# Moving the two weight-only products (landmark/output mix and publish/expand) earlier, into the upper halves of PSUM banks 6 and 7

A Trainium2 kernel in raw Bass, reviewed for correctness before it was run.

## The reference

~~~python
import numpy as np
import jax
import jax.numpy as jnp
def _softmax(x, axis=-1):
    return jax.nn.softmax(x, axis=axis)
def _gelu(x):
    return jax.nn.gelu(x, approximate=True)
def _silu(x):
    return jax.nn.silu(x)
def _sigmoid(x):
    return jax.nn.sigmoid(x)
def _layernorm(x, axis=-1, eps=1e-05):
    m = jnp.mean(x, axis=axis, keepdims=True)
    v = jnp.var(x, axis=axis, keepdims=True)
    return (x - m) / jnp.sqrt(v + eps)
def _scatter_add(tgt, idx, src, axis=0):
    return tgt.at[idx].add(src)
def _segment_sum(src, seg, n):
    return jax.ops.segment_sum(src, seg, n)
kernel_name = 'mk_vit_tower_d1_tok_img1024_r4_d2c3ae'
def setup_inputs(seed: int=0):
    np.random.seed(seed)
    _w = jnp.asarray
    def _rec_inputs():
        import jax
        import jax.numpy as jnp
        _rk = jax.random.key(seed)
        x = -0.000222058 + 0.999998 * jax.random.normal(jax.random.fold_in(_rk, 1), (16, 3, 96, 96), jnp.float32)
        return x
    x = _rec_inputs()
    def _L0_tok_setup():
        import jax, jax.numpy as jnp
        import numpy as np
        P = 16
        C = 3
        D = 256
        def _patchify(x, p):
            B, Cc, H, W = x.shape
            gh, gw = (H // p, W // p)
            x = x.reshape(B, Cc, gh, p, gw, p)
            x = x.transpose(0, 2, 4, 1, 3, 5)
            return x.reshape(B, gh * gw, Cc * p * p)
        key = jax.random.key(seed)
        k1, k2, k3, k4, k5 = jax.random.split(key, 5)
        patch_dim = C * P * P
        s1 = 1.0 / np.sqrt(patch_dim)
        s2 = 1.0 / np.sqrt(D)
        return {'x': jax.random.normal(k1, (32, C, 128, 128), dtype=jnp.float32), 'W1': jax.random.uniform(k2, (patch_dim, D), jnp.float32, -s1, s1), 'b1': jax.random.uniform(k3, (D,), jnp.float32, -s1, s1), 'W2': jax.random.uniform(k4, (D, D), jnp.float32, -s2, s2), 'b2': jax.random.uniform(k5, (D,), jnp.float32, -s2, s2)}
    _L0_tok_all = _L0_tok_setup()
    _L0_tok_in = {k: v for k, v in _L0_tok_all.items() if k in ('W1', 'b1', 'W2', 'b2')}
    del _L0_tok_all
    def _L0_attn_setup():
        import jax, jax.numpy as jnp
        import numpy as np
        import math
        B, S, D = (4, 512, 256)
        H, DEG, DH, BUS, SLOTS = (8, 4, 32, 128, 64)
        EPS = 1.1920929e-07
        def _rms(x, w):
            return x * jax.lax.rsqrt(jnp.mean(x * x, axis=-1, keepdims=True) + EPS) * w
        key = jax.random.key(seed)
        ks = jax.random.split(key, 20)
        g = lambda k, shape, s=0.02: jax.random.normal(k, shape, jnp.float32) * s
        return {'x': jax.random.normal(ks[0], (B, S, D), jnp.float32), 'w_norm_in': jnp.ones((D,), jnp.float32), 'w_norm_out': jnp.ones((D,), jnp.float32), 'router_w1': g(ks[1], (D, D // 2)), 'router_w2': g(ks[2], (D // 2, 3)), 'router_b2': jnp.full((3,), 0.5, jnp.float32), 'ttt_w1': g(ks[3], (D, D // 4)), 'ttt_b1': jnp.zeros((D // 4,), jnp.float32), 'ttt_w2': g(ks[4], (D // 4, H * DEG)), 'ttt_b2': jnp.zeros((H * DEG,), jnp.float32), 'lambdas': jnp.array([0.9995, 0.9995, 0.997, 0.997, 0.995, 0.995, 0.97, 0.95], jnp.float32), 'slr_wq1': g(ks[5], (D, DH)), 'slr_wq2': g(ks[6], (D, DH)), 'slr_wk1': g(ks[7], (D, DH)), 'slr_wk2': g(ks[8], (D, DH)), 'slr_wv': g(ks[9], (D, DH)), 'slr_wo': g(ks[10], (DH, D)), 'slr_lam': jnp.array(0.5, jnp.float32), 'landmarks': g(ks[11], (SLOTS, D), 0.5), 'mix_w': g(ks[12], (2 * D, D)), 'bus_compress': g(ks[13], (D, BUS)), 'bus_expand': g(ks[14], (BUS, D)), 'bus_publish': g(ks[15], (BUS, BUS))}
    _L0_attn_all = _L0_attn_setup()
    _L0_attn_in = {k: v for k, v in _L0_attn_all.items() if k in ('w_norm_in', 'w_norm_out', 'router_w1', 'router_w2', 'router_b2', 'ttt_w1', 'ttt_b1', 'ttt_w2', 'ttt_b2', 'lambdas', 'slr_wq1', 'slr_wq2', 'slr_wk1', 'slr_wk2', 'slr_wv', 'slr_wo', 'slr_lam', 'landmarks', 'mix_w', 'bus_compress', 'bus_expand', 'bus_publish')}
    del _L0_attn_all
    def _L0_ffn_setup():
        import jax, jax.numpy as jnp
        import numpy as np
        import math
        BETA = 0.9
        THRESHOLD = 1.0
        NUM_STEPS = 5
        ALPHA = 2.0
        @jax.custom_vjp
        def spike_fn(u):
            return (u > 0).astype(u.dtype)
        def _spike_fwd(u):
            return (spike_fn(u), u)
        def _spike_bwd(u, g):
            s = jnp.pi / 2.0 * ALPHA * u
            return (g * (ALPHA / 2.0) / (1.0 + s * s),)
        spike_fn.defvjp(_spike_fwd, _spike_bwd)
        key = jax.random.key(seed)
        k1, k2, k3 = jax.random.split(key, 3)
        n_embd = 256
        x = jax.random.normal(k1, (4, 512, n_embd), dtype=jnp.float32)
        W_fc = jax.random.normal(k2, (4 * n_embd, n_embd), dtype=jnp.float32) / math.sqrt(n_embd)
        W_proj = jax.random.normal(k3, (n_embd, 4 * n_embd), dtype=jnp.float32) / math.sqrt(4 * n_embd)
        return {'x': x, 'W_fc': W_fc, 'W_proj': W_proj}
    _L0_ffn_all = _L0_ffn_setup()
    _L0_ffn_in = {k: v for k, v in _L0_ffn_all.items() if k in ('W_fc', 'W_proj')}
    del _L0_ffn_all
    return {'x': x, 'L0_tok_W1': _L0_tok_in['W1'], 'L0_tok_b1': _L0_tok_in['b1'], 'L0_tok_W2': _L0_tok_in['W2'], 'L0_tok_b2': _L0_tok_in['b2'], 'L0_attn_w_norm_in': _L0_attn_in['w_norm_in'], 'L0_attn_w_norm_out': _L0_attn_in['w_norm_out'], 'L0_attn_router_w1': _L0_attn_in['router_w1'], 'L0_attn_router_w2': _L0_attn_in['router_w2'], 'L0_attn_router_b2': _L0_attn_in['router_b2'], 'L0_attn_ttt_w1': _L0_attn_in['ttt_w1'], 'L0_attn_ttt_b1': _L0_attn_in['ttt_b1'], 'L0_attn_ttt_w2': _L0_attn_in['ttt_w2'], 'L0_attn_ttt_b2': _L0_attn_in['ttt_b2'], 'L0_attn_lambdas': _L0_attn_in['lambdas'], 'L0_attn_slr_wq1': _L0_attn_in['slr_wq1'], 'L0_attn_slr_wq2': _L0_attn_in['slr_wq2'], 'L0_attn_slr_wk1': _L0_attn_in['slr_wk1'], 'L0_attn_slr_wk2': _L0_attn_in['slr_wk2'], 'L0_attn_slr_wv': _L0_attn_in['slr_wv'], 'L0_attn_slr_wo': _L0_attn_in['slr_wo'], 'L0_attn_slr_lam': _L0_attn_in['slr_lam'], 'L0_attn_landmarks': _L0_attn_in['landmarks'], 'L0_attn_mix_w': _L0_attn_in['mix_w'], 'L0_attn_bus_compress': _L0_attn_in['bus_compress'], 'L0_attn_bus_expand': _L0_attn_in['bus_expand'], 'L0_attn_bus_publish': _L0_attn_in['bus_publish'], 'L0_ffn_W_fc': _L0_ffn_in['W_fc'], 'L0_ffn_W_proj': _L0_ffn_in['W_proj']}
def reference(x, L0_tok_W1, L0_tok_b1, L0_tok_W2, L0_tok_b2, L0_attn_w_norm_in, L0_attn_w_norm_out, L0_attn_router_w1, L0_attn_router_w2, L0_attn_router_b2, L0_attn_ttt_w1, L0_attn_ttt_b1, L0_attn_ttt_w2, L0_attn_ttt_b2, L0_attn_lambdas, L0_attn_slr_wq1, L0_attn_slr_wq2, L0_attn_slr_wk1, L0_attn_slr_wk2, L0_attn_slr_wv, L0_attn_slr_wo, L0_attn_slr_lam, L0_attn_landmarks, L0_attn_mix_w, L0_attn_bus_compress, L0_attn_bus_expand, L0_attn_bus_publish, L0_ffn_W_fc, L0_ffn_W_proj):
    import jax
    import jax.numpy as jnp
    def _L0_tok_ref(x, W1, b1, W2, b2):
        import jax, jax.numpy as jnp
        import numpy as np
        P = 16
        C = 3
        D = 256
        def _patchify(x, p):
            B, Cc, H, W = x.shape
            gh, gw = (H // p, W // p)
            x = x.reshape(B, Cc, gh, p, gw, p)
            x = x.transpose(0, 2, 4, 1, 3, 5)
            return x.reshape(B, gh * gw, Cc * p * p)
        patches = _patchify(x, P)
        h = jax.nn.silu(jnp.einsum('blk,kd->bld', patches, W1) + b1)
        return jnp.einsum('bld,de->ble', h, W2) + b2
    def _L0_attn_ref(x, w_norm_in, w_norm_out, router_w1, router_w2, router_b2, ttt_w1, ttt_b1, ttt_w2, ttt_b2, lambdas, slr_wq1, slr_wq2, slr_wk1, slr_wk2, slr_wv, slr_wo, slr_lam, landmarks, mix_w, bus_compress, bus_expand, bus_publish):
        import jax, jax.numpy as jnp
        import numpy as np
        import math
        B, S, D = (4, 512, 256)
        H, DEG, DH, BUS, SLOTS = (8, 4, 32, 128, 64)
        EPS = 1.1920929e-07
        def _rms(x, w):
            return x * jax.lax.rsqrt(jnp.mean(x * x, axis=-1, keepdims=True) + EPS) * w
        b, s, d = x.shape
        hd = d // H
        residual = x
        xn = _rms(x, w_norm_in)
        route_in = xn.mean(axis=1)
        logits = jax.nn.silu(route_in @ router_w1) @ router_w2 + router_b2
        probs = jax.nn.softmax(logits, axis=-1)
        p_medium, p_full = (probs[:, 1], probs[:, 2])
        ttt = (jax.nn.silu(route_in @ ttt_w1 + ttt_b1) @ ttt_w2 + ttt_b2).reshape(b, H, DEG)
        ttt_scale = 0.1 * jnp.tanh(ttt)
        xh = xn.reshape(b, s, H, hd).transpose(1, 0, 2, 3)
        lam = lambdas[None, :, None]
        def ema_step(state, xt):
            state = lam * state + (1.0 - lam) * xt
            return (state, state)
        _, ys = jax.lax.scan(ema_step, jnp.zeros((b, H, hd), x.dtype), xh)
        ssm_out = ys.transpose(1, 0, 2, 3).reshape(b, s, d)
        q1, q2 = (xn @ slr_wq1, xn @ slr_wq2)
        k1, k2 = (xn @ slr_wk1, xn @ slr_wk2)
        v = xn @ slr_wv
        sc = 1.0 / math.sqrt(DH)
        a1 = jax.nn.softmax(jnp.einsum('bqd,bkd->bqk', q1, k1) * sc, axis=-1)
        a2 = jax.nn.softmax(jnp.einsum('bqd,bkd->bqk', q2, k2) * sc, axis=-1)
        ctx = jnp.einsum('bqk,bkd->bqd', a1 - slr_lam * a2, v)
        slr_out = ctx @ slr_wo
        mixed = ssm_out + (p_medium + p_full)[:, None, None] * slr_out
        qy = xn[:, -1:, :]
        kk = jnp.broadcast_to(landmarks[None], (b, SLOTS, d))
        attn = jax.nn.softmax(jnp.einsum('bqd,bkd->bqk', qy, kk) / math.sqrt(d), axis=-1)
        arc_ctx = jnp.einsum('bqk,bkd->bqd', attn, kk)
        mixed = mixed.at[:, -1:, :].add(p_full[:, None, None] * arc_ctx)
        out = jnp.concatenate([mixed, xn], axis=-1) @ mix_w
        out = residual + _rms(out, w_norm_out)
        summary = out.mean(axis=1, keepdims=True) @ bus_compress
        published = summary @ bus_publish
        aw = jax.nn.softmax(jnp.einsum('bqd,bkd->bqk', summary, published) / math.sqrt(BUS), axis=-1)
        context = jnp.einsum('bqk,bkd->bqd', aw, published)
        out = out + 0.1 * (context @ bus_expand)
        return out
    def _L0_ffn_ref(x, W_fc, W_proj):
        import jax, jax.numpy as jnp
        import numpy as np
        import math
        BETA = 0.9
        THRESHOLD = 1.0
        NUM_STEPS = 5
        ALPHA = 2.0
        @jax.custom_vjp
        def spike_fn(u):
            return (u > 0).astype(u.dtype)
        def _spike_fwd(u):
            return (spike_fn(u), u)
        def _spike_bwd(u, g):
            s = jnp.pi / 2.0 * ALPHA * u
            return (g * (ALPHA / 2.0) / (1.0 + s * s),)
        spike_fn.defvjp(_spike_fwd, _spike_bwd)
        h = jnp.square(jax.nn.relu(jnp.einsum('bsd,fd->bsf', x, W_fc)))
        y = jnp.einsum('bsf,df->bsd', h, W_proj)
        def step(mem, _):
            reset = jax.lax.stop_gradient(spike_fn(mem - THRESHOLD))
            mem_new = BETA * mem + y - reset * THRESHOLD
            spk = spike_fn(mem_new - THRESHOLD)
            return (mem_new, spk)
        mem0 = jnp.zeros_like(y)
        _, spks = jax.lax.scan(step, mem0, None, length=NUM_STEPS)
        return jnp.sum(spks, axis=0) / NUM_STEPS
    h = _L0_tok_ref(x, L0_tok_W1, L0_tok_b1, L0_tok_W2, L0_tok_b2)
    h = h + _L0_attn_ref(_layernorm(h, axis=-1), L0_attn_w_norm_in, L0_attn_w_norm_out, L0_attn_router_w1, L0_attn_router_w2, L0_attn_router_b2, L0_attn_ttt_w1, L0_attn_ttt_b1, L0_attn_ttt_w2, L0_attn_ttt_b2, L0_attn_lambdas, L0_attn_slr_wq1, L0_attn_slr_wq2, L0_attn_slr_wk1, L0_attn_slr_wk2, L0_attn_slr_wv, L0_attn_slr_wo, L0_attn_slr_lam, L0_attn_landmarks, L0_attn_mix_w, L0_attn_bus_compress, L0_attn_bus_expand, L0_attn_bus_publish)
    h = h + _L0_ffn_ref(_layernorm(h, axis=-1), L0_ffn_W_fc, L0_ffn_W_proj)
    return h
_drawn_inputs = setup_inputs
def setup_inputs(seed=0):
    import zlib
    import numpy as np
    out = dict(_drawn_inputs(seed))
    spreads = {'L0_attn_w_norm_in': (1.0, 0.2),
     'L0_attn_w_norm_out': (1.0, 0.2),
     'L0_attn_router_b2': (0.5, 0.6),
     'L0_attn_ttt_b1': (0.0, 0.1),
     'L0_attn_ttt_b2': (0.0, 0.1)}
    factors = {'L0_attn_router_w1': 8.0,
     'L0_attn_router_w2': 8.0,
     'L0_attn_slr_wq1': 8.0,
     'L0_attn_slr_wq2': 8.0,
     'L0_attn_slr_wk1': 8.0,
     'L0_attn_slr_wk2': 8.0,
     'L0_attn_slr_wv': 8.0,
     'L0_attn_slr_wo': 8.0,
     'L0_attn_landmarks': 8.0,
     'L0_attn_bus_compress': 8.0,
     'L0_attn_bus_expand': 8.0,
     'L0_attn_bus_publish': 8.0}
    for name, (base, spread) in spreads.items():
        noise = np.random.default_rng([zlib.crc32(name.encode()), seed]).standard_normal(out[name].shape)
        drawn = base * np.exp(spread * noise) if base else spread * noise
        out[name] = jnp.asarray(drawn.astype(out[name].dtype))
    for name, factor in factors.items():
        out[name] = (out[name] * factor).astype(out[name].dtype)
    return out
~~~

## The kernel before

This version passed the check below.

Parts that the change does not touch are left out, as marked.

~~~python
from contextlib import ExitStack
import numpy as np
import concourse.bass as bass
from concourse import mybir
ALU = mybir.AluOpType
ACT = mybir.ActivationFunctionType
F32 = mybir.dt.float32
F32R = mybir.dt.float32r
AX = mybir.AxisListType
P = 128
D = 256
DF = D // P
B = 16
GRID = 6
S = GRID * GRID
T = B * S
PATCH = 16
KP = 3 * PATCH * PATCH // P
DH = 32
SLOTS = 64
BUS = 128
F = 1024
MF = F // P
PAIR = 2 * S
NPAIR = B // 2
HALF = 64
HEADS = 8
EPS_LN = 1e-5
EPS_RMS = 1.1920929e-07
BETA, THRESHOLD, NUM_STEPS = 0.9, 1.0, 5
G_IMAGES = (10, 6)
G_TILES = (3, 2)
G_FIRST = (0, G_IMAGES[0])
G_TOKENS = tuple(n * S for n in G_IMAGES)
G_AT = (0, G_TOKENS[0])
NG = len(G_IMAGES)
NB = max(G_IMAGES)
NT = sum(G_TILES)
GT = max(G_TOKENS)
TILES = [(g, G_AT[g] + j * (G_TOKENS[g] // G_TILES[g]), G_TOKENS[g] // G_TILES[g])
         for g in range(NG) for j in range(G_TILES[g])]
TILES_OF = [[t for t, tile in enumerate(TILES) if tile[0] == g] for g in range(NG)]
PAIRS_OF = [range(G_FIRST[g] // 2, (G_FIRST[g] + G_IMAGES[g]) // 2) for g in range(NG)]
NBUF = 3
FILL = (3, 1, 3, 2)
WARM = 9
WC = 512
W2_AT, B2_AT = 0, DF * D
PACK_A = B2_AT + D
VEC = 3 * DF + 3 + 1
QK_AT = 0
V_AT = QK_AT + DF * P
R1_AT = V_AT + DF * DH
LW_AT = R1_AT + DF * P
R2_AT = LW_AT + DF * (SLOTS + DH)
WO_AT = R2_AT + 3
PACK_B = WO_AT + D
BUS_AT = 2 * DF * D
PACK_C = BUS_AT + D + BUS + D
PACK_F = DF * F
PACK_P = MF * D
# ... lines 62 to 83 left out
def build(nc, v_d, pw0_d, pw1_d, a_d, b_d, c_d, f_d, p_d, out_d):
    thresholds = spike_thresholds()
    ctx = ExitStack()
    with ctx:
        def sb(name, shape, dtype=F32):
            return ctx.enter_context(nc.sbuf_tensor(name, shape, dtype))
        def sem(name):
            return ctx.enter_context(nc.semaphore(name))
        W0 = D + G_TOKENS[0]
        PW = KP * (D + T)
# ... lines 94 to 117 left out
        rw1 = wb[:, R1_AT:LW_AT].rearrange("p (k n) -> p k n", k=DF)
        lmwo = wb[:, LW_AT:R2_AT].rearrange("p (k n) -> p k n", k=DF)
        rw2 = wb[:, R2_AT:WO_AT]
        w_out = wb[:, WO_AT:PACK_B]
        mix = wc[:, 0:BUS_AT].rearrange("p (k n) -> p k n", k=2 * DF)
        compress_t = wc[:, BUS_AT:BUS_AT + D]
        publish_t = wc[:, BUS_AT + D:BUS_AT + D + BUS]
        expand = wc[:, BUS_AT + D + BUS:PACK_C]
        ident = sb("ident", [P, P])
        image_sum = sb("image_sum", [P, NT, B])
# ... lines 128 to 148 left out
        out2 = sb("out2", [P, NT, D])
        lmwo_mix = sb("lmwo_mix", [SLOTS + DH, D])
        pub_exp = sb("pub_exp", [BUS, D])
        bus_w = sb("bus_w", [P, DF, D])
        Q_AT = [G_AT[g] + g * (HALF - S) for g in range(NG)]
        qs = sb("qs", [2 * DH, T + NG * (HALF - S)])
        ks = sb("ks", [2 * DH, T])
        vs = sb("vs", [PAIR, NPAIR, DH])
        route = sb("route", [P, DF, B])
        rhid, rexp, rden, rrec = (sb(n, [P, B]) for n in ("rhid", "rexp", "rden", "rrec"))
# ... lines 159 to 170 left out
        ssum = sb("ssum", [P, 2, NPAIR])
        srec = sb("srec", [P, 2, NPAIR])
        sfac = sb("sfac", [P, NPAIR])
        sp = sb("sp", [P, 2, NPAIR, S])
        probs = sb("probs", [P, NPAIR, PAIR])
        probs_t = sb("probs_t", [PAIR, NPAIR, PAIR])
        arc_m = sb("arc_m", [NB, NG])
        arc_b = sb("arc_b", [NB, NG])
        arc_e = sb("arc_e", [NB, NG, SLOTS])
        arc_s = sb("arc_s", [NB, NG])
        arc_r = sb("arc_r", [NB, NG])
        arc_p = sb("arc_p", [NB, NG, SLOTS])
        comb = sb("comb", [SLOTS + DH, T])
        ssm = sb("ssm", [P, DF, T])
        sqj = sb("sqj", [P, D])
        ssq = sb("ssq", [P, NT])
        rve = sb("rve", [P, NT])
        rr = sb("rr", [P, NT])
        rms = sb("rms", [P, NT, D])
        h1p = sb("h1p", [P, NT, D])
        mean = sb("mean", [P, NG, DF, NB])
        row = sb("row", [NB, NG, D])
        h1 = h1p
        stats2 = sb("stats2", [P, NT, 6])
        mv2 = sb("mv2", [P, NT, 2])
        ve2 = sb("ve2", [P, NT])
        rs2 = sb("rs2", [P, NT])
        yhat = rms
        f_hi, f_lo = sb("f_hi", [P, DF, T], F32R), sb("f_lo", [P, DF, T], F32R)
        relu = sb("relu", [P, NBUF, GT])
        square = sb("square", [P, NBUF, GT])
        count, result = xhat, a
        bank = [ctx.enter_context(nc.psum_tensor(f"bank{i}", [P, 512], F32)) for i in range(8)]
        def ps_z(g, m):
            return bank[2 * g + m][:, 0:G_TOKENS[g]]
        XT_BANKS = [6, 0, 4, 0, 0]
        H_BANKS = [4, 5, 4, 2, 3]
        def ps_h(t):
            return bank[H_BANKS[t]][:, 0:D]
        def ps_xt(t, f):
            if t in TILES_OF[0]:
                return bank[XT_BANKS[t] + f][:, 0:P]
            return bank[XT_BANKS[t]][:, f * P:(f + 1) * P]
        ps_qk = [bank[0][:, 0:n] for n in G_TOKENS]
        ps_v = [bank[1][0:PAIR, 0:len(js) * DH] for js in PAIRS_OF]
        ps_lw = bank[4][0:SLOTS + DH, 0:D]
        ps_pe = bank[1][:, 0:D]
        ps_bus = bank[1][:, :].rearrange("p (f n) -> p f n", f=DF)
        def ps_s(g, i):
            n = len(PAIRS_OF[g])
            return bank[6 + i][:, 0:n * S].rearrange("p (j k) -> p j k", j=n)
        def images_of(g):
            return slice(G_FIRST[g], G_FIRST[g] + G_IMAGES[g])
        def ps_hid(g):
            return bank[5][:, 0:B][:, images_of(g)]
        def ps_lg(g):
            return bank[5][:, B:4 * B].rearrange("p (j b) -> p j b", j=3)[:, :, images_of(g)]
        def ps_arc(g):
            return bank[4][0:G_IMAGES[g], 0:SLOTS]
        def ps_arct(g):
            return bank[4][0:SLOTS, SLOTS:SLOTS + G_IMAGES[g]]
        PT = [[(0, PAIRS_OF[0][0:3]), (1, PAIRS_OF[0][3:])], [(1, PAIRS_OF[1])]]
        def ps_pt(b, n):
            return bank[b][0:PAIR, 0:n * P].rearrange("p (j q) -> p j q", j=n)
        def ps_c(g):
            return bank[(7, 5)[g]][SLOTS:SLOTS + DH, 0:G_TOKENS[g]]
        O_AT = [(2, 0), (2, D), (3, 0), (6, 0), (6, D)]
        Y_PARTS = [(0, 0, D, 4), (1, 0, D, 5), (2, 0, D, 6), (3, 0, D, 7), (4, 0, D, 4)]
        X_BANKS = [2, 0, 3, 6, 7]
        YT_BANKS = [7, 4, 5, 1, 0]
        FC_BANKS = [0, 2, 3]
        def ps_o(t):
            b_, at = O_AT[t]
            return bank[b_][:, at:at + D]
        def ps_x(t):
            return bank[X_BANKS[t]][:, 0:D]
        def ps_m(g, f):
            return bank[5][:, f * NB:f * NB + G_IMAGES[g]]
        def ps_row(g):
            return bank[5][0:G_IMAGES[g], D:2 * D]
        def ps_yt(t):
            return bank[YT_BANKS[t]][:, 0:D].rearrange("p (f n) -> p f n", f=DF)
        def ps_f(i):
            return bank[FC_BANKS[i % len(FC_BANKS)]][:, 0:G_TOKENS[i // MF]]
        def ps_y(i):
            t, _, cols, b_ = Y_PARTS[i]
            return bank[b_][0:TILES[t][2], 0:cols]
        names = """v_in warm_ready out2_ready row_ready row_taken a_in b_in c_in f_in p_in const_zero const_ready pad_ready lam_ready mixs_ready
        rw2b_ready w1lo_ready pwhi_ready pwlo_ready wfhi_ready wflo_ready wphi_ready wplo_ready
        z_ready hidden_ready h_ready h0_ready stats_ready mv_ready ve_ready rs_ready nm_ready
        xhat_ready a_ready xt_ready xt_act xt_dve lw_ready pe_ready bus_ready lw_taken
        pe_taken bus_taken qk_ready q_taken k_taken v_ready v_taken route_ready r_ready
        rexp_ready rden_ready rrec_ready rhid_ready lg_ready lg_added lg_max lg_shift lg_exp lg_sum lg_gsum lg_rec gate_ready
        pfull_ready s_ready smax_ready sh_ready se_ready ssum_ready srec_ready sfac_ready neg_ready
        sp_ready probs_ready pt_ready pt_taken c_ready c_taken arc_ready arcm_ready arcb_ready
        arce_ready arcr_ready arcp_ready arct_ready arc_taken ssm_ready o_ready ssq_ready rve_ready
        rr_ready rms_ready h1p_ready m_ready mean_ready x_ready h1_ready
# ... lines 268 to 279 left out
        def _(sp_):
# ... lines 281 to 283 left out
            for h in range(2):
                sp_.dma_start(pw[:, G1 + h * n:G1 + (h + 1) * n], pw1_d[:, h * n:(h + 1) * n]).then_inc(pw1_in[h], 16)
                if h == 0:
                    sp_.dma_start(wa[:, :], a_d).then_inc(s["a_in"], 16)
            sp_.dma_start(wb[:, :], b_d).then_inc(s["b_in"], 16)
            sp_.dma_start(wc[:, :], c_d).then_inc(s["c_in"], 16)
            sp_.wait_ge(s["w1lo_ready"], KP)
            sp_.wait_ge(s["pwlo_ready"], KP + 2)
            sp_.dma_start(wf[:, :], f_d).then_inc(s["f_in"], 16)
            sp_.dma_start(wp[:, :], p_d).then_inc(s["p_in"], 16)
            for i, (t, c0, cols, _) in enumerate(Y_PARTS):
                _, t0, n = TILES[t]
                sp_.wait_ge(s["result_ready"], i + 1)
                sp_.dma_start(out_d[t0:t0 + n, c0:c0 + cols], result[0:n, t, c0:c0 + cols]).then_inc(s["out_sem"], 16)
            sp_.wait_ge(s["out_sem"], 16 * len(Y_PARTS))
        @block.gpsimd
        def _(pool):
# ... lines 301 to 335 left out
            g_.memset(probs[:, :, :], 0.0).then_inc(s["pad_ready"], 1)
            g_.memset(comb[0:SLOTS, :], 0.0).then_inc(s["pad_ready"], 1)
            for g in range(NG):
                at = Q_AT[g] + G_TOKENS[g]
# ... lines 340 to 381 left out
            for t in TILES_OF[0]:
                ln_power(t)
            pool.wait_ge(s["b_in"], 16)
            for j in range(3):
                g_.tensor_copy(rw2_b[:, j, :], rw2[:, j:j + 1].to_broadcast([P, P])).then_inc(s["rw2b_ready"], 1)
            pool.wait_ge(s["c_in"], 16)
            pool.wait_ge(s["lam_ready"], 2 * DF + 1)
            for f in range(DF):
# ... lines 390 to 424 left out
        def _(act):
            e = nc.scalar
            act.dma_start(vec[:, :], v_d).then_inc(s["v_in"], 16)
            act.wait_ge(s["warm_ready"], 2)
            e.activation(loaded[:, 0:1], loaded[:, 1:2], ACT.Silu)
            for k in range(KP):
                act.wait_ge(pw0_in[k], 16)
                e.activation(pw_hi[:, k * W0:(k + 1) * W0], pw[:, k * W0:(k + 1) * W0],
                             ACT.Copy).then_inc(s["pwhi_ready"], 1)
            n1 = K1 * G_TOKENS[1]
            for h in range(2):
                act.wait_ge(pw1_in[h], 16)
                e.activation(pw_hi[:, G1 + h * n1:G1 + (h + 1) * n1], pw[:, G1 + h * n1:G1 + (h + 1) * n1],
                             ACT.Copy).then_inc(s["pwhi_ready"], 1)
            def silu(g):
                for m in range(DF):
                    act.wait_ge(s["z_ready"], g * DF + m + 1)
                    e.activation(hidden[:, m, group_span(g)], ps_z(g, m), ACT.Silu,
                                 bias=b1[:, m:m + 1]).then_inc(s["hidden_ready"], 1)
            def normed(t):
                n = TILES[t][2]
                act.wait_ge(s["nm_ready"], t + 1)
                e.activation(xhat[0:n, t, :], h0[0:n, t, :], ACT.Identity, bias=nm[0:n, t, 1:2],
                             scale=rs[0:n, t, 1:2]).then_inc(s["xhat_ready"], 1)
# ... lines 449 to 452 left out
            def take_xt(t):
                _, t0, n = TILES[t]
                act.wait_ge(s["xt_ready"], t + 1)
                for f in range(1 if t in TILES_OF[0] else DF):
                    last = e.activation(xT[:, f, t0:t0 + n], ps_xt(t, f)[:, 0:n], ACT.Copy,
                                        scale=w_in[:, f:f + 1])
                last.then_inc(s["xt_act"], 1)
            def take_q(g):
                act.wait_ge(s["qk_ready"], g + 1)
                e.activation(qs[:, Q_AT[g]:Q_AT[g] + G_TOKENS[g]], ps_qk[g][0:2 * DH, :], ACT.Copy,
                             scale=float(DH) ** -0.5).then_inc(s["q_taken"], 1)
            def take_v(g):
                act.wait_ge(s["v_ready"], g + 1)
                j0, n = PAIRS_OF[g][0], len(PAIRS_OF[g])
                e.activation(vs[:, j0:j0 + n, :].rearrange("p j d -> p (j d)"), ps_v[g],
                             ACT.Copy).then_inc(s["v_taken"], 1)
            def router_hidden(g):
                act.wait_ge(s["r_ready"], g + 1)
                e.activation(rexp[:, images_of(g)], ps_hid(g), ACT.Exp, scale=-1.0 / S).then_inc(s["rexp_ready"], 1)
            def exps(g):
                j0, n = PAIRS_OF[g][0], len(PAIRS_OF[g])
                act.wait_ge(s["sh_ready"], g + 1)
                e.activation(se[:, :, j0:j0 + n, :], sh[:, :, j0:j0 + n, :], ACT.Exp).then_inc(s["se_ready"], 1)
            def exp_router(g):
                act.wait_ge(s["lg_shift"], g + 1)
                e.activation(lge[:, images_of(g), :], lgd[:, images_of(g), :], ACT.Exp).then_inc(s["lg_exp"], 1)
            def exp_arc(g):
                nb = G_IMAGES[g]
                act.wait_ge(s["arcb_ready"], g + 1)
                e.activation(arc_e[0:nb, g, :], ps_arc(g), ACT.Exp, bias=arc_b[0:nb, g:g + 1],
                             scale=float(D) ** -0.5, accum_out=arc_s[0:nb, g:g + 1]).then_inc(s["arce_ready"], 1)
            def take_probs(n_, g, part):
                act.wait_ge(s["pt_ready"], n_ + 1)
                b_, js = PT[g][part]
                e.activation(probs_t[:, js[0]:js[0] + len(js), :].rearrange("k j (i q) -> k j i q", i=2),
                             ps_pt(b_, len(js)).rearrange("k j (i q) -> k j i q", i=2)[:, :, :, 0:S],
                             ACT.Copy).then_inc(s["pt_taken"], 1)
            def squares(t):
                n = TILES[t][2]
                act.wait_ge(s["o_ready"], [1, 1, 2, 3, 3][t])
                if t >= 1:
                    act.wait_ge(s["ssq_ready"], t)
                e.activation(sqj[0:n, :], ps_o(t)[0:n, :], ACT.Square, scale=float(D) ** -0.5,
                             accum_out=ssq[0:n, t:t + 1]).then_inc(s["ssq_ready"], 1)
            def take_row(g):
                nb = G_IMAGES[g]
                act.wait_ge(s["row_ready"], g + 1)
                e.activation(row[0:nb, g, :], ps_row(g), ACT.Copy).then_inc(s["row_taken"], 1)
            def take_h1(t):
                n = TILES[t][2]
                act.wait_ge(s["x_ready"], t + 1)
                e.activation(h1[0:n, t, :], ps_x(t)[0:n, :], ACT.Copy).then_inc(s["h1_ready"], 1)
            def f_high(t):
                _, t0, n = TILES[t]
                act.wait_ge(s["yt_ready"], t + 1)
                e.activation(f_hi[:, :, t0:t0 + n], ps_yt(t)[:, :, 0:n], ACT.Copy).then_inc(s["fhi_ready"], 1)
            def high_part(w, hi, c, ready):
                at = slice(c * WC, (c + 1) * WC)
                e.activation(hi[:, at], w[:, at], ACT.Copy).then_inc(ready, 1)
            def relu_of(i):
                g = i // MF
                act.wait_ge(s["fc_ready"], i + 1)
                if i >= NBUF:
                    act.wait_ge(s["square_ready"], i - NBUF + 1)
                e.activation(relu[:, i % NBUF, 0:G_TOKENS[g]], ps_f(i), ACT.Relu).then_inc(s["relu_ready"], 1)
            def hid_high(i):
                g, m = divmod(i, MF)
                act.wait_ge(s["relu_ready"], i + 1)
                e.activation(hid_hi[:, m, group_span(g)], relu[:, i % NBUF, 0:G_TOKENS[g]],
                             ACT.Square).then_inc(s["hidhi_ready"], 1)
            act.wait_ge(s["v_in"], 16)
            silu(0)
            for t in TILES_OF[0]:
                normed(t)
            for t in TILES_OF[0]:
                take_xt(t)
            silu(1)
            e.activation(loaded[:, 0:1], loaded[:, 1:2], ACT.Exp)
            take_q(0)
            router_hidden(0)
            exps(0)
            normed(3)
            take_v(0)
            take_xt(3)
            act.wait_ge(s["lw_ready"], 1)
            e.activation(lmwo_mix[:, :], ps_lw, ACT.Copy).then_inc(s["lw_taken"], 1)
            normed(4)
            exp_router(0)
            exp_arc(0)
            take_xt(4)
            take_probs(0, 0, 0)
            take_probs(1, 0, 1)
            act.wait_ge(s["f_in"], 16)
            high_part(wf, wf_hi, 0, s["wfhi_ready"])
            layernorm(0)
            high_part(wf, wf_hi, 1, s["wfhi_ready"])
            router_hidden(1)
            layernorm(1)
            layernorm(2)
            squares(0)
            squares(1)
            squares(2)
            act.wait_ge(s["pe_ready"], 1)
            e.activation(pub_exp[:, :], ps_pe, ACT.Copy).then_inc(s["pe_taken"], 1)
            take_q(1)
            act.wait_ge(s["bus_ready"], 1)
            e.activation(bus_w[:, :, :], ps_bus, ACT.Copy).then_inc(s["bus_taken"], 1)
            exp_router(1)
            exp_arc(1)
            high_part(wf, wf_hi, 2, s["wfhi_ready"])
            exps(1)
            high_part(wf, wf_hi, 3, s["wfhi_ready"])
            act.wait_ge(s["p_in"], 16)
            high_part(wp, wp_hi, 0, s["wphi_ready"])
            high_part(wp, wp_hi, 1, s["wphi_ready"])
            layernorm(3)
            take_row(0)
            high_part(wp, wp_hi, 2, s["wphi_ready"])
            for t in TILES_OF[0]:
                take_h1(t)
            take_v(1)
            high_part(wp, wp_hi, 3, s["wphi_ready"])
            layernorm(4)
            f_high(0)
            f_high(1)
            f_high(2)
            take_probs(2, 1, 0)
            for i in range(MF):
                relu_of(i)
                hid_high(i)
                if i == 1:
                    squares(3)
                    squares(4)
            take_row(1)
            f_high(3)
            f_high(4)
            for i in range(MF, NG * MF):
                relu_of(i)
                hid_high(i)
        @block.tensor
        def _(pe):
            mm = nc.tensor.matmul
            def mm_split(out, left, right, start, stop):
                mm(out, left[0], right[1], start=start, stop=False)
                mm(out, left[1], right[0], start=False, stop=False)
                return mm(out, left[0], right[0], start=False, stop=stop)
            def keep_warm(b_, n):
                for _ in range(n):
                    mm(bank[b_][:, :], warm[:, 0:P], warm[:, :], start=True, stop=True)
            def tokenizer_up(g, ks):
                for k in ks:
# ... lines 604 to 616 left out
            def tokenizer_down(t):
# ... lines 618 to 621 left out
                for k in range(DF):
                    last = mm(ps_h(t)[0:n, :], hidden[:, k, t0:t0 + n], w2[:, k, :],
                              start=(k == 0), stop=(k == DF - 1))
                last.then_inc(s["h_ready"], 1)
# ... lines 626 to 629 left out
            def transpose_x(t):
                n = TILES[t][2]
                pe.wait_ge(s["xhat_ready"], t + 1)
                if t == 4:
                    pe.wait_ge(s["xt_act"], 4)
                transposes(lambda f: ps_xt(t, f), xhat[:, t, :], n).then_inc(s["xt_ready"], 1)
            def queries_keys(g):
                pe.wait_ge(s["xt_act"], TILES_OF[g][-1] + 1)
                pe.wait_ge(s["xt_dve"], G_TILES[0])
                if g >= 1:
                    pe.wait_ge(s["pt_taken"], 1)
                for k in range(DF):
                    last = mm(ps_qk[g], wqk[:, k, :], xT[:, k, group_span(g)],
                              start=(k == 0), stop=(k == DF - 1))
                last.then_inc(s["qk_ready"], 1)
            def values(g):
                if g >= 1:
                    pe.wait_ge(s["bus_taken"], 1)
                for jj, j in enumerate(PAIRS_OF[g]):
                    for k in range(DF):
                        last = mm(ps_v[g][:, jj * DH:(jj + 1) * DH], xT[:, k, j * PAIR:(j + 1) * PAIR],
                                  wv[:, k, :], start=(k == 0), stop=(k == DF - 1))
                last.then_inc(s["v_ready"], 1)
            def scores(g):
# ... lines 654 to 659 left out
                for i in range(2):
                    for b in range(G_FIRST[g], G_FIRST[g] + G_IMAGES[g]):
                        row = HALF * (b % 2)
                        last = mm(ps_s(g, i)[row:row + HALF, (b - G_FIRST[g]) // 2, :],
                                  qs[i * DH:(i + 1) * DH, q0 + b * S:q0 + b * S + HALF],
                                  ks[i * DH:(i + 1) * DH, b * S:(b + 1) * S], start=True, stop=True)
                    last.then_inc(s["s_ready"], 1)
            def router_up(g):
                pe.wait_ge(s["route_ready"], g + 1)
                for k in range(DF):
                    last = mm(ps_hid(g), rw1[:, k, :], route[:, k, images_of(g)],
                              start=(k == 0), stop=(k == DF - 1))
                last.then_inc(s["r_ready"], 1)
# ... lines 673 to 678 left out
            def arc_logits(g):
                if g >= 1:
                    pe.wait_ge(s["arc_taken"], g)
                for k in range(DF):
                    last = mm(ps_arc(g), xT[:, k, G_AT[g] + S - 1:G_AT[g] + G_TOKENS[g]:S], lmwo[:, k, 0:SLOTS],
                              start=(k == 0), stop=(k == DF - 1))
                last.then_inc(s["arc_ready"], 1)
# ... lines 686 to 689 left out
            def transpose_probs(g):
                pe.wait_ge(s["probs_ready"], 2 * (g + 1))
                pe.wait_ge(s["v_taken"], g + 1)
                for b_, js in PT[g]:
                    for jj, j in enumerate(js):
                        last = nc.tensor.transpose(ps_pt(b_, len(js))[:, jj, :], probs[:, j, :], ident[:, :])
                    last.then_inc(s["pt_ready"], 1)
            def context(g):
                pe.wait_ge(s["v_taken"], g + 1)
                if g >= 1:
                    pe.wait_ge(s["flo_ready"], 3)
                pe.wait_ge(s["pt_taken"], len(PT[0]) if g == 0 else len(PT[0]) + len(PT[1]))
                for jj, j in enumerate(PAIRS_OF[g]):
                    last = mm(ps_c(g)[:, jj * PAIR:(jj + 1) * PAIR], vs[:, j, :], probs_t[:, j, :],
                              start=True, stop=True)
                last.then_inc(s["c_ready"], 1)
            def mixer(g, part, tiles=None):
# ... lines 707 to 709 left out
                for t in tiles or TILES_OF[g]:
                    _, t0, n = TILES[t]
                    for k in range(DF):
                        left, right = (xT, mix[:, DF + k, :]) if part == 0 else (ssm, mix_ssm[:, k, :])
                        mm(ps_o(t)[0:n, :], left[:, k, t0:t0 + n], right,
                           start=(part == 0 and k == 0 and O_AT[t][1] == 0), stop=False,
                           skip_group_check=True)
            def mixer_end(g):
                pe.wait_ge(s["c_taken"], g + 1)
                pe.wait_ge(s["arc_taken"], g + 1)
                for t in TILES_OF[g]:
                    _, t0, n = TILES[t]
                    last = mm(ps_o(t)[0:n, :], comb[:, t0:t0 + n], lmwo_mix[:, :],
                              start=False, stop=True, skip_group_check=True)
                    if t + 1 == NT or O_AT[t + 1][0] != O_AT[t][0]:
                        last.then_inc(s["o_ready"], 1)
            def image_means(g, tiles=None):
                for t in tiles or TILES_OF[g]:
                    pe.wait_ge(s["out2_ready"], t + 1)
                    for f in range(DF):
                        n = TILES[t][2]
                        last = mm(ps_m(g, f), out2[0:n, t, f * P:(f + 1) * P],
                                  image_sum[0:n, t, G_FIRST[g]:G_FIRST[g] + G_IMAGES[g]],
                                  start=(t == TILES_OF[g][0] and f == 0), stop=(t == TILES_OF[g][-1]),
                                  skip_group_check=True)
                if t == TILES_OF[g][-1]:
                    last.then_inc(s["m_ready"], 1)
            def bus_rows(g):
                pe.wait_ge(s["mean_ready"], g + 1)
                pe.wait_ge(s["bus_taken"], 1)
                for k in range(DF):
                    last = mm(ps_row(g), mean[:, g, k, 0:G_IMAGES[g]], bus_w[:, k, :],
                              start=(k == 0), stop=(k == DF - 1))
                last.then_inc(s["row_ready"], 1)
            def residual(t):
                n = TILES[t][2]
                pe.wait_ge(s["h1p_ready"], max(t + 1, 2))
                mm(ps_x(t)[0:n, :], ident[0:n, 0:n], h1p[0:n, t, :], start=True, stop=False)
            def bus_spread(g):
                nb = G_IMAGES[g]
                pe.wait_ge(s["row_taken"], g + 1)
                for t in TILES_OF[g]:
                    _, t0, n = TILES[t]
                    at = t0 - G_AT[g]
                    mm(ps_x(t)[0:n, :], image_row[0:nb, at:at + n], row[0:nb, g, :],
                       start=(g > 0), stop=True).then_inc(s["x_ready"], 1)
            def transpose_y(t):
                n = TILES[t][2]
                pe.wait_ge(s["yhat_ready"], t + 1)
                transposes(lambda f: ps_yt(t)[:, f, :], yhat[:, t, :], n).then_inc(s["yt_ready"], 1)
            def mlp_up(i):
                g, m = divmod(i, MF)
                if m == 0:
                    pe.wait_ge(s["fhi_ready"], TILES_OF[g][-1] + 1)
                    pe.wait_ge(s["flo_ready"], TILES_OF[g][-1] + 1)
                if i >= len(FC_BANKS):
                    pe.wait_ge(s["relu_ready"], i - len(FC_BANKS) + 1)
                for k in range(DF):
                    at = slice(k * F + m * P, k * F + (m + 1) * P)
                    last = mm_split(ps_f(i), (wf_hi[:, at], wf_lo[:, at]),
                                    (f_hi[:, k, group_span(g)], f_lo[:, k, group_span(g)]),
                                    start=(k == 0), stop=(k == DF - 1))
                last.then_inc(s["fc_ready"], 1)
            def mlp_down(i):
                t, c0, cols, _ = Y_PARTS[i]
                g, t0, n = TILES[t]
                if i == 1:
                    pe.wait_ge(s["row_taken"], 2)
                elif i == 2:
                    pe.wait_ge(s["h1_ready"], 4)
                elif i >= 4:
                    pe.wait_ge(s["result_ready"], i - 3)
                for m in range(MF):
                    if t == TILES_OF[g][0]:
                        j = MF * g + m
                        if j % 3 == 2:
                            pe.wait_ge(s["hidlo_dve"], (j + 1) // 3)
                        else:
                            pe.wait_ge(s["hidlo_pool"], by_pool(j + 1))
                    if m * D % WC == 0 and t == 0:
                        pe.wait_ge(s["wplo_ready"], m * D // WC + 1)
                    at = slice(m * D + c0, m * D + c0 + cols)
                    last = mm_split(ps_y(i), (hid_hi[:, m, t0:t0 + n], hid_lo[:, m, t0:t0 + n]),
                                    (wp_hi[:, at], wp_lo[:, at]), start=(m == 0), stop=(m == MF - 1))
                last.then_inc(s["y_ready"], 1)
            pe.wait_ge(s["warm_ready"], 1)
            keep_warm(7, WARM)
            tokenizer_up(0, range(KP))
            tokenizer_up(1, range(2))
            pe.wait_ge(s["a_in"], 16)
            for t in TILES_OF[0]:
                tokenizer_down(t)
            tokenizer_up(1, range(2, KP - 1))
            pe.wait_ge(s["const_ready"], 9)
            transpose_x(0)
            transpose_x(1)
            tokenizer_up(1, [KP - 1])
            pe.wait_ge(s["h0_ready"], G_TILES[0])
            transpose_x(2)
            pe.wait_ge(s["b_in"], 16)
            queries_keys(0)
            tokenizer_down(3)
            router_up(0)
            pe.wait_ge(s["pad_ready"], 2 + NG)
            scores(0)
            tokenizer_down(4)
            values(0)
            router_logits(0)
            transpose_x(3)
            pe.wait_ge(s["c_in"], 16)
            for k in range(DF):
                last = mm(ps_lw, lmwo[:, k, :], mix[:, k, :], start=(k == 0), stop=(k == DF - 1))
            last.then_inc(s["lw_ready"], 1)
            pe.wait_ge(s["h0_ready"], NT)
            mixer(0, 0, [0])
            pe.wait_ge(s["lw_taken"], 1)
            arc_logits(0)
            mixer(0, 0, [1])
            transpose_x(4)
            mixer(0, 0, [2])
            pe.wait_ge(s["xt_act"], NT)
            transpose_probs(0)
            mixer(0, 1, [0])
            context(0)
            arc_transpose(0)
            mixer(0, 1, [1])
            router_up(1)
            mixer(0, 1, [2])
            mixer_end(0)
            pe.wait_ge(s["pt_taken"], len(PT[0]))
            mm(ps_pe, publish_t, expand, start=True, stop=True).then_inc(s["pe_ready"], 1)
            router_logits(1)
            queries_keys(1)
            pe.wait_ge(s["pe_taken"], 1)
            for f in range(DF):
                last = mm(ps_bus[:, f, :], compress_t[:, f * P:(f + 1) * P], pub_exp[:, :],
                          start=True, stop=True)
            last.then_inc(s["bus_ready"], 1)
            arc_logits(1)
            scores(1)
            pe.wait_ge(s["lg_added"], NG)
            image_means(0)
            residual(0)
            bus_rows(0)
            arc_transpose(1)
            pe.wait_ge(s["q_taken"], 2)
            pe.wait_ge(s["k_taken"], 2)
            residual(1)
            residual(2)
            pe.wait_ge(s["sh_ready"], 2)
            keep_warm(7, 3)
            bus_spread(0)
            values(1)
            mixer(1, 0)
            pe.wait_ge(s["arc_taken"], NG)
            for t in TILES_OF[0]:
                transpose_y(t)
            transpose_probs(1)
            mixer(1, 1)
            pe.wait_ge(s["wflo_ready"], DF * F // WC)
            for i in range(MF):
                mlp_up(i)
                if i == 0:
                    context(1)
                if i == 1:
                    mixer_end(1)
                if i == 6:
                    image_means(1)
            bus_rows(1)
            mlp_down(0)
            bus_spread(1)
            mlp_down(1)
            transpose_y(3)
            transpose_y(4)
            mlp_down(2)
            for i in range(MF, 2 * MF):
                mlp_up(i)
            mlp_down(3)
            mlp_down(4)
        @block.vector
        def _(dve):
# ... lines 891 to 929 left out
            def take_k(g):
                dve.wait_ge(s["qk_ready"], g + 1)
                v.tensor_copy(ks[:, group_span(g)], ps_qk[g][2 * DH:4 * DH, :]).then_inc(s["k_taken"], 1)
            def route_of(g):
                for f in range(DF):
# ... lines 935 to 938 left out
            def shift_scores(g):
                j0, n = PAIRS_OF[g][0], len(PAIRS_OF[g])
                for i in range(2):
                    dve.wait_ge(s["s_ready"], 2 * g + i + 1)
# ... lines 943 to 952 left out
            def probs_factors(g):
                j0, n = PAIRS_OF[g][0], len(PAIRS_OF[g])
                dve.wait_ge(s["se_ready"], g + 1)
                v.tensor_reduce(ssum[:, :, j0:j0 + n], se[:, :, j0:j0 + n, :], AX.X, ALU.add).then_inc(s["ssum_ready"], 1)
# ... lines 957 to 961 left out
            def make_probs(g):
                j0, n = PAIRS_OF[g][0], len(PAIRS_OF[g])
                v.tensor_tensor(sp[:, 0, j0:j0 + n, :], se[:, 0, j0:j0 + n, :],
                                srec[:, 0, j0:j0 + n].unsqueeze(2).to_broadcast([P, n, S]),
# ... lines 966 to 1019 left out
            def gated_arc(g):
                dve.wait_ge(s["arct_ready"], g + 1)
                dve.wait_ge(s["pfull_ready"], g + 1)
                v.tensor_tensor(comb[0:SLOTS, G_AT[g] + S - 1:G_AT[g] + G_TOKENS[g]:S], ps_arct(g),
                                p_full[0:SLOTS, images_of(g)], ALU.mult).then_inc(s["arc_taken"], 1)
            def gated_context(g):
                b0, nb = G_FIRST[g], G_IMAGES[g]
# ... lines 1027 to 1152 left out
            for t in TILES_OF[0]:
                take_xt(t)
            dve.wait_ge(s["xt_act"], G_TILES[0])
            dve.wait_ge(s["xt_dve"], G_TILES[0])
            route_of(0)
# ... lines 1158 to 1179 left out
            router_gates(0)
            dve.wait_ge(s["xt_act"], NT)
            route_of(1)
            arc_probs(0)
# ... lines 1184 to 1187 left out
            router_hidden(1)
            dve.wait_ge(s["b_in"], 16)
            rms_arg(0)
            rms_arg(1)
# ... lines 1192 to 1297 left out
def kernel(**inputs):
# ... lines 1299 to 1302 left out
    args = [nc.dram_tensor(n, v.shape, mybir.dt.from_np(v.dtype), kind="ExternalInput").ap()
            for n, v in arrays.items()]
    out = nc.dram_tensor("out_dram", (T, D), F32, kind="ExternalOutput").ap()
# ... lines 1306 to 1309 left out
~~~

## The change

The products `lmwo` × `mix` and `publish_t` × `expand` depend only on weights, so they can run while the tensor engine waits for the layernorm of the first tiles. The change issues them around the first `transpose_x` calls and places their outputs in columns 256:512 of banks 7 and 6, which the transposes and the scores leave free. The scalar engine evacuates both right after `silu(1)`, before its exp table load. This takes two matmul-then-copy round trips out of the later, busier part of the schedule.

~~~diff
--- before.py
+++ after.py
@@ -212,10 +212,10 @@
                 return bank[XT_BANKS[t] + f][:, 0:P]
             return bank[XT_BANKS[t]][:, f * P:(f + 1) * P]
         ps_qk = [bank[0][:, 0:n] for n in G_TOKENS]
         ps_v = [bank[1][0:PAIR, 0:len(js) * DH] for js in PAIRS_OF]
-        ps_lw = bank[4][0:SLOTS + DH, 0:D]
-        ps_pe = bank[1][:, 0:D]
+        ps_lw = bank[7][0:SLOTS + DH, D:2 * D]
+        ps_pe = bank[6][:, D:2 * D]
         ps_bus = bank[1][:, :].rearrange("p (f n) -> p f n", f=DF)
         def ps_s(g, i):
             n = len(PAIRS_OF[g])
             return bank[6 + i][:, 0:n * S].rearrange("p (j k) -> p j k", j=n)
@@ -526,17 +526,19 @@
                 normed(t)
             for t in TILES_OF[0]:
                 take_xt(t)
             silu(1)
+            act.wait_ge(s["lw_ready"], 1)
+            e.activation(lmwo_mix[:, :], ps_lw, ACT.Copy).then_inc(s["lw_taken"], 1)
+            act.wait_ge(s["pe_ready"], 1)
+            e.activation(pub_exp[:, :], ps_pe, ACT.Copy).then_inc(s["pe_taken"], 1)
             e.activation(loaded[:, 0:1], loaded[:, 1:2], ACT.Exp)
             take_q(0)
             router_hidden(0)
             exps(0)
             normed(3)
             take_v(0)
             take_xt(3)
-            act.wait_ge(s["lw_ready"], 1)
-            e.activation(lmwo_mix[:, :], ps_lw, ACT.Copy).then_inc(s["lw_taken"], 1)
             normed(4)
             exp_router(0)
             exp_arc(0)
             take_xt(4)
@@ -551,10 +553,8 @@
             layernorm(2)
             squares(0)
             squares(1)
             squares(2)
-            act.wait_ge(s["pe_ready"], 1)
-            e.activation(pub_exp[:, :], ps_pe, ACT.Copy).then_inc(s["pe_taken"], 1)
             take_q(1)
             act.wait_ge(s["bus_ready"], 1)
             e.activation(bus_w[:, :, :], ps_bus, ACT.Copy).then_inc(s["bus_taken"], 1)
             exp_router(1)
@@ -799,31 +799,34 @@
             pe.wait_ge(s["a_in"], 16)
             for t in TILES_OF[0]:
                 tokenizer_down(t)
             tokenizer_up(1, range(2, KP - 1))
+            pe.wait_ge(s["b_in"], 16)
+            pe.wait_ge(s["c_in"], 16)
+            for k in range(DF):
+                last = mm(ps_lw, lmwo[:, k, :], mix[:, k, :], start=(k == 0), stop=(k == DF - 1))
+            last.then_inc(s["lw_ready"], 1)
             pe.wait_ge(s["const_ready"], 9)
             transpose_x(0)
             transpose_x(1)
             tokenizer_up(1, [KP - 1])
             pe.wait_ge(s["h0_ready"], G_TILES[0])
             transpose_x(2)
-            pe.wait_ge(s["b_in"], 16)
+            pe.wait_ge(s["xt_act"], 1)
+            mm(ps_pe, publish_t, expand, start=True, stop=True).then_inc(s["pe_ready"], 1)
             queries_keys(0)
             tokenizer_down(3)
             router_up(0)
             pe.wait_ge(s["pad_ready"], 2 + NG)
+            pe.wait_ge(s["pe_taken"], 1)
+            pe.wait_ge(s["lw_taken"], 1)
             scores(0)
             tokenizer_down(4)
             values(0)
             router_logits(0)
             transpose_x(3)
-            pe.wait_ge(s["c_in"], 16)
-            for k in range(DF):
-                last = mm(ps_lw, lmwo[:, k, :], mix[:, k, :], start=(k == 0), stop=(k == DF - 1))
-            last.then_inc(s["lw_ready"], 1)
             pe.wait_ge(s["h0_ready"], NT)
             mixer(0, 0, [0])
-            pe.wait_ge(s["lw_taken"], 1)
             arc_logits(0)
             mixer(0, 0, [1])
             transpose_x(4)
             mixer(0, 0, [2])
@@ -835,13 +838,11 @@
             mixer(0, 1, [1])
             router_up(1)
             mixer(0, 1, [2])
             mixer_end(0)
-            pe.wait_ge(s["pt_taken"], len(PT[0]))
-            mm(ps_pe, publish_t, expand, start=True, stop=True).then_inc(s["pe_ready"], 1)
             router_logits(1)
             queries_keys(1)
-            pe.wait_ge(s["pe_taken"], 1)
+            pe.wait_ge(s["pt_taken"], len(PT[0]))
             for f in range(DF):
                 last = mm(ps_bus[:, f, :], compress_t[:, f * P:(f + 1) * P], pub_exp[:, :],
                           start=True, stop=True)
             last.then_inc(s["bus_ready"], 1)
~~~

## The check

The check is the build for the chip, then a run in the instruction-level simulator with its race detector on. The run must end, and the outputs must be finite and agree with the reference within bounds. The ways it can end:

A. it passes
B. a data race: two accesses to the same memory (SBUF, PSUM or DRAM) that nothing orders, a PSUM bank conflict among them
C. a semaphore race: a wait that different increments can meet, or an increment or clear that is not ordered with a wait and can change what the wait sees
D. deadlock or hang: instructions wait on each other for ever, whether the build finds the cycle, the simulator stops, or the run times out
E. NaN or inf turns up in an output or on the way
F. wrong values: finite, but they differ from the reference by more than the check allows
G. a read of memory that was never written or still holds another tile's data, or an access out of bounds
H. the build refuses the kernel: no space, an operand or instruction that the hardware rules do not allow, or a check of the builder such as low-precision accumulation
I. the chip stops the program with an error

## The review, before the run

**Bank 7, `ps_lw` (highest risk).** The PE writes `bank[7][0:96, 256:512]` after `b_in` and `c_in`. `transpose_x(0)` then writes `bank[7][:, 0:P]`, because `XT_BANKS[0] + 1 = 7`.

- PE against PE is program order. A later start clears written-bits, not data, and the `lw` group is already closed by then.
- PE against the ACT copy is ordered. ACT passes `take_xt(2)` (`xt_ready` ≥ 3) and `lw_ready` ≥ 1 before it reads, and the next PE write to bank 7 is `scores(0)`, behind the new `lw_taken` wait.
- DVE against ACT is the doubtful pair. For group 0, ACT's `take_xt` covers only f=0 (`range(1 if t in TILES_OF[0] else DF)`), so DVE's `take_xt(0)` must read f=1 from bank 7, all partitions. ACT's `lmwo_mix` copy reads bank 7, partitions 0:96. Quadrants 0–2 are shared.

A path that orders those two reads would have to run through one of ACT's waits.

- `xt_ready` ≥ 3 needs `h0_ready` ≥ 3 and `xhat_ready` ≥ 3. These rest on DVE and Pool work that must precede DVE's three consecutive `take_xt` calls.
- `z_ready` ≥ 4 comes from `tokenizer_up(1, [KP - 1])`, also independent of `xt_dve`.
- `lw_ready` is raised before the transpose is even issued.
- The first visible PE wait on `xt_dve` is in `queries_keys(0)`, after `ps_pe`. ACT first learns of it through `qk_ready` in `take_q(0)`, which follows the copy.

So the two reads are unordered. The Trainium skill's PSUM page counts two different engines on one bank and quadrant as a collision, two reads and disjoint columns included.

The older layout avoids this pair everywhere it is visible. Tiles 0–2 use one bank per f, while tiles 3 and 4 share bank 0 with ACT as sole reader. `take_q` and `take_k` use different quadrants. In time DVE is probably finished long before, so only an order-based detector that counts read pairs will object.

**Bank 6, `ps_pe`.** The bank holds the f=0 half of tile 0, read by ACT only. `pe.wait_ge(s["xt_act"], 1)` orders that read before the matmul. `pe_taken` ≥ 1 precedes `scores(0)`. Safe.

**Banks released.** Bank 4 before `arc_logits(0)`: the tile 2 transpose was read under `xt_act` ≥ 3. Safe. Bank 1 before `ps_bus`: `pt_taken` ≥ 2 and `v_taken` ≥ 1 are already required in `context(0)`. Safe.

**Lost indirect ordering.** The old `pe_taken` wait also told the PE that `squares(2)` had finished. Banks 2 and 3 are next rewritten by `residual`, behind `h1p_ready`. `scores(1)` reads the new `qs`, so it needs `q_taken` = 2, which follows `squares` on ACT. `queries_keys(1)` keeps `pt_taken` ≥ 1 for bank 0. No new hole found.

**Deadlock.** `c_in` is the last DMA that SP issues before its own waits, so an early PE wait on it ends. ACT waits for `pe_ready`, which needs `xt_act` ≥ 1, already given by ACT's earlier `take_xt(0)`. `pe_taken` and `lw_taken` are waited on after `router_up(0)`, and ACT reaches both copies without `scores(0)`. No cycle.

**Counts.** `lw_ready`, `lw_taken`, `pe_ready` and `pe_taken` each rise once and are waited on at 1. `xt_act` rises only on ACT, in order.

**Shapes and data.** Columns 256:512 fit the 512-column bank and miss the 180 score columns and 128 transpose columns. Both copies use fp32 operands as before. `mixer_end(0)` and `ps_bus` read `lmwo_mix` and `pub_exp` after their taken waits. Values are unchanged.

**Least trusted place:** the ACT copy of `ps_lw` in bank 7 beside DVE's read of tile 0's second transpose, with no `xt_dve` wait on ACT.

Chances: A 38, B 54, C 1, D 3, E 1, F 1, G 1, H 1, I 0.

Forecast: B.

## The result

The version failed with a data race.

~~~text
PsumBankConflict: PSUM bank conflict (core 0): Activation READ(bank7) and the earlier DVE READ(bank7) both use PSUM bank 7, partitions 0-31, and nothing orders them: the earlier instruction is DVE instruction #25 and engine Activation is only synchronized with DVE instructions through #24. Two engines may not access one 2048-byte PSUM bank within the same 32-partition quadrant at the same time, reads included and whether or not their bytes overlap (here partitions 0-127 on DVE and 0-95 on Activation): the bank is one single-ported RAM per partition and the hardware does not arbitrate. On trn2 the NEFF runs to completion and NRT reports TRAINIUM_NC_ERROR_TYPE_PSUM_COLLISION (NRT_EXEC_COMPLETED_WITH_ERR, code 1004), a colliding read can return corrupted data and a colliding Activation or DVE write is mostly dropped; measured for every pairing of a PE write, an Activation read or write and a DVE read or write in one block, clean across quadrants and across banks. Order the two with a semaphore wait, or put them on different banks. (neuron-cc's scheduler fences such pairs, in a pass concourse does not run; Tile serializes the accesses to each PSUM bank.)
Prior Instruction I-1111 : DVE TensorScalarPtr wait:S[xt_ready]>=1 out=[dt.float32@xT_set+576:[[1152, 128], [1, 120]]] in=[dt.float32@bank7_set:[[512, 128], [1, 120]], dt.float32@vectors_set+3:[[10, 128], [1, 1]]] op0=AluOpType.mult reverse0=False op1=AluOpType.bypass reverse1=False apply_transpose=False is_tensor_scalar_addr=False is_scalar_tensor_tensor=False is_tensor_tensor_scan=False negate_second_output=False  update:S[xt_dve]++1
Current Instruction I-264 : ACT Activation wait:S[lw_ready]>=1 out=[dt.float32@lmwo_mix_set:[[256, 96], [1, 256]]] in=[dt.float32@bank7_set+256:[[512, 96], [1, 256]], 0, 1, 0] func=ActivationFunctionType.Copy  update:S[lw_taken]++1
~~~

## The repair

A later version passed the same check. Against the failing version:

~~~diff
--- before.py
+++ after.py
@@ -522,18 +522,19 @@
                              ACT.Square).then_inc(s["hidhi_ready"], 1)
             act.wait_ge(s["v_in"], 16)
             silu(0)
             for t in TILES_OF[0]:
                 normed(t)
             for t in TILES_OF[0]:
                 take_xt(t)
             silu(1)
             act.wait_ge(s["lw_ready"], 1)
+            act.wait_ge(s["xt_dve"], 1)
             e.activation(lmwo_mix[:, :], ps_lw, ACT.Copy).then_inc(s["lw_taken"], 1)
             act.wait_ge(s["pe_ready"], 1)
             e.activation(pub_exp[:, :], ps_pe, ACT.Copy).then_inc(s["pe_taken"], 1)
             e.activation(loaded[:, 0:1], loaded[:, 1:2], ACT.Exp)
             take_q(0)
             router_hidden(0)
             exps(0)
             normed(3)
             take_v(0)
~~~

## Why

**The fault.** The change moves `ps_lw` from bank 4 to bank 7: `ps_lw = bank[7][0:SLOTS + DH, D:2 * D]`, partitions 0 to 95, columns 256 to 511. Bank 7 also holds the second half of tile 0's transpose, because `XT_BANKS[0]` is 6 and `ps_xt` gives group 0's tiles one bank per f. That half is read by DVE. ACT's `take_xt` takes only f=0 for group 0 (`range(1 if t in TILES_OF[0] else DF)`).

The two instructions printed by the tool match this. I-1111 on DVE reads `bank7_set`, 120 columns on 128 partitions, and writes `xT_set+576`. T is 576, so that is f=1 at token 0: tile 0, whose 120 tokens are 360 / 3. I-264 on ACT reads `bank7_set+256` on 96 partitions into `lmwo_mix_set`.

**Why nothing orders them.** DVE's read waits for `xt_ready` ≥ 1, raised by `transpose_x(0)`. ACT's copy waits for `lw_ready` ≥ 1, which the PE raises before it issues that transpose. ACT has also passed `xt_ready` ≥ 3 in `take_xt(2)` and `z_ready` ≥ 4 in `silu(1)`.

These are raised by PE instructions issued before `queries_keys(0)`, the first visible PE wait on `xt_dve`. In the code shown, ACT first inherits that wait through `qk_ready` in `take_q(0)`, after the copy. So ACT knows of DVE work that fed the transposes, but not of the read that followed. The message puts it in numbers: the read is DVE instruction #25, and ACT is synchronized through #24.

The columns are disjoint (0 to 119 against 256 to 511), but quadrants 0 to 2 are shared. The message counts reads and non-overlapping bytes as a conflict. In bank 4 the copy met no DVE `take_xt`: that bank held tile 2's f=0 half, which ACT itself reads. There was also an `xt_dve` wait on the path to its old place, through `take_q(0)`.

**The repair.** One line does it: `act.wait_ge(s["xt_dve"], 1)` before the copy. I-1111 itself carries `update:S[xt_dve]++1` and is tile 0's read, so a count of 1 means that this read is done. It adds the missing edge, so it cures the race.

It cannot close a cycle through `lw_taken`. DVE's read needs `transpose_x(0)`, and the PE issues that before it waits for `lw_taken` ahead of `scores(0)`. The repaired version passed. The diff holds nothing else.

The `ps_pe` copy needed no such line. Bank 6 holds tile 0's f=0 half, read by ACT alone, and `pe.wait_ge(s["xt_act"], 1)` orders that read before the PE writes there.

**Not settled.** Which wait gives ACT its knowledge of DVE through #24 lies partly in lines left out. Whether the two reads overlapped in simulated time is not stated. The message calls DVE's the earlier one and objects to the missing order.

## On a chip

It could do harm: the Trainium skill's PSUM page says two engines reading one bank and quadrant at once raise `PSUM_COLLISION` (status 1004), even at disjoint columns, and that colliding reads mostly return wrong data. That needs the two reads to coincide, and nothing shown tells whether they would on a chip, where this version was not run.

## The review in hindsight

The review was right in letter and place: bank 7, ACT's copy of `ps_lw` against DVE's read of tile 0's second half. The deciding step was to note that ACT takes only f=0 in group 0, infer DVE's share from that, and then go through the last waits that ACT had passed: `xt_ready` ≥ 3, `z_ready` ≥ 4, `lw_ready`. It found that the first edge from `xt_dve` reaches ACT through `take_q(0)`, after the copy. The tool's "only synchronized with DVE instructions through #24" agrees with its claim that ACT inherits the work before DVE's `take_xt` calls and nothing later.

Its one loose remark is "DVE is probably finished long before". That is a guess about timing with no figure behind it, and the run gives none. It also left 38 in 100 for a pass although every route it listed had come up empty. Its remark on detectors suggests that the margin came from doubt whether pairs of reads are counted, and the skill page it cited includes them.

## What to carry to other kernels

When a PSUM result moves to another bank, list every engine that touches any column of that bank in the same 32-partition quadrants, reads included. Disjoint columns do not separate two engines.
For each pair on different engines, find the wait that carries completion of the first access to the second engine. A semaphore raised by the producer of both data orders neither reader against the other, unless the producer had itself waited for one of them before raising it.
A move earlier in an engine's queue can also lose the edges inherited from waits it used to follow, so check those too.
